# A change to a kernel

A Trainium2 kernel in Tile for eight cores. Each change is traced through the code before it is run; then its result is given, and at the end why.

## The inputs

From the reference program:

~~~python
kernel_name = 'mk_conv_attn_hybrid_d2_conv_nhwc384_0b9d5f'
~~~

The reference program's inputs, by name, type and shape, before any split over the cores:

~~~text
x: bfloat16 [8, 32, 32, 384]
L0_conv_qkv_w: bfloat16 [384, 1152]
L0_conv_qkv_b: bfloat16 [1152]
L0_conv_proj_w: bfloat16 [384, 384]
L0_conv_proj_b: bfloat16 [384]
L0_conv_rel_pos_h: bfloat16 [63, 64]
L0_conv_rel_pos_w: bfloat16 [63, 64]
L1_attn_Wq: bfloat16 [384, 384]
L1_attn_Wk: bfloat16 [384, 384]
L1_attn_Wv: bfloat16 [384, 384]
L1_attn_Wo: bfloat16 [384, 384]
L1_attn_bo: bfloat16 [384]
L1_ffn_c_fc_1: bfloat16 [1536, 32]
L1_ffn_c_fc_2: bfloat16 [1, 12]
L1_ffn_c_proj_1: bfloat16 [32, 1536]
L1_ffn_c_proj_2: bfloat16 [12, 1]
~~~

## The kernel

This version passes the check below.

~~~python
import numpy as np
from contextlib import ExitStack
from concourse import bass, mybir
BF = mybir.dt.bfloat16
F32 = mybir.dt.float32
ACT = mybir.ActivationFunctionType
ALU = mybir.AluOpType
ET = mybir.EngineType
T = 1024
C = 384
NS = 8
NH = 6
SCALE = 0.125
def input_shard_spec():
    return {"x": (("core_a", "core_b", "hbm"), None, None, None)}
class Sched:
    def __init__(self, kinds):
        self.ops, self.kinds = [], kinds
        self.slots = {k: [0.0] * n for k, n in kinds.items()}
        self.held = {}
        self.nrel, self.relt = {}, {}
    def preheld(self, kind, idx, key):
        self.slots[kind][idx] = None
        self.held.setdefault(key, []).append((kind, idx))
    def op(self, eng, fn, deps=(), acq=(), rel=(), t=0.0, tbl=None):
        o = dict(eng=eng, fn=fn, deps=[d for d in deps if d is not None], acq=acq, rel=rel, t=t, tbl=tbl,
                 i=len(self.ops), end=None)
        self.ops.append(o)
        for r in rel:
            self.nrel[r] = self.nrel.get(r, 0) + 1
        return o
    def run(self, window=60.0):
        free, table = {}, None
        todo = list(self.ops)
        while todo:
            cands = []
            for o in todo:
                if any(d["end"] is None for d in o["deps"]):
                    continue
                t, ok = o["t"], True
                for kind, _ in o["acq"]:
                    fr = [x for x in self.slots[kind] if x is not None]
                    if not fr:
                        ok = False
                        break
                    t = max(t, min(fr))
                if not ok:
                    continue
                best = None
                for e, d in o["eng"].items():
                    st = t
                    for p in o["deps"]:
                        st = max(st, p["end"] + (180 if p["on"] != e else (0 if e in ("PE", "ACT") else 60)))
                    st = max(st, free.get(e, 0.0))
                    if o["tbl"] and e == "ACT" and table and table != o["tbl"]:
                        st += 1283
                    if best is None or st + d < best[0] + best[2]:
                        best = (st, e, d)
                cands.append((best[0], o, best))
                if len(cands) > 150:
                    break
            assert cands, "scheduler is stuck"
            lo = min(c[0] for c in cands)
            st, o, (_, e, d) = min((c for c in cands if c[0] <= lo + window), key=lambda c: c[1]["i"])
            for kind, key in o["acq"]:
                sl = self.slots[kind]
                i = min((j for j in range(len(sl)) if sl[j] is not None), key=lambda j: sl[j])
                sl[i] = None
                self.held.setdefault(key, []).insert(0, (kind, i))
            o["on"], o["end"] = e, st + d
            free[e] = st + d
            if o["tbl"] and e == "ACT":
                table = o["tbl"]
            o["fn"](e)
            for r in o["rel"]:
                self.nrel[r] -= 1
                self.relt[r] = max(self.relt.get(r, 0.0), o["end"])
                if self.nrel[r] == 0:
                    for kind, i in self.held[r]:
                        self.slots[kind][i] = self.relt[r] + 180
            todo.remove(o)
    def slot(self, key):
        return self.held[key][0][1]
def kernel(tc, ins, outs):
    nc = tc.nc
    out = outs[0]
    with ExitStack() as es:
        pool = lambda name, bufs=1, **kw: es.enter_context(tc.tile_pool(name=name, bufs=bufs, **kw))
        cst, per = pool("cst"), pool("per")
        psp = pool("psp", 1, space=bass.MemoryType.PSUM)
        S = Sched({"S": 2, "g": 4, "pT": 2, "p1": 4, "aT": 4, "xn": 3, "ty": 2, "to": 2, "hT": 2})
        qk1 = per.tile([128, 3, 2, T], BF, name="qk1")
        ao = per.tile([128, NS, C], BF, name="ao")
        x1 = per.tile([128, NS, C], F32, name="x1")
        x_sb = per.tile([128, NS, C], BF, name="x_sb")
        rbuf = per.tile([128, 2, NS, NH], F32, name="rbuf")
        vaug = per.tile([128, NS, NH, 65], BF, name="vaug")
        aug = per.tile([128, 2, NH, T], BF, name="aug")
        qaug, kaug = aug[:, 0], aug[:, 1]
        misc = per.tile([128, 12288], BF, name="misc")
        xT = misc[:, 0:3072].rearrange("p (k t) -> p k t", k=3)
        xn1T = xT
        wqkv = misc[:, 3072:6528].rearrange("p (k n) -> p k n", k=3)
        fc1 = misc[:, 6528:6912].rearrange("p (f a) -> p f a", f=12)
        pj1 = misc[0:32, 6912:8448]
        gmat = misc[:, 8448:9600].rearrange("p (k n) -> p k n", k=3)
        evs = [aug[:, i].rearrange("p h t -> p (h t)").rearrange("p (r s f) -> p r s f", r=8, s=2) for i in range(2)]
        evs += [misc[:, i * 6144:(i + 1) * 6144].rearrange("p (r s f) -> p r s f", r=8, s=2) for i in range(2)]
        pT = [per.tile([128, NS, T], BF, name=f"pT{i}") for i in range(2)]
        p1 = [pT[i // 2][:, (i % 2) * 4:(i % 2) * 4 + 4, :].rearrange("p a b -> p (a b)")
              .rearrange("p (r n) -> p r n", r=2) for i in range(4)]
        aTb = [per.tile([128, 3, 128], BF, name=f"aT{i}") for i in range(4)]
        xnb = [per.tile([128, C], BF, name=f"xn{i}") for i in range(3)]
        tyb = [per.tile([128, 32, 12], F32, name=f"ty{i}") for i in range(2)]
        tob = [per.tile([128, 32, 12], F32, name=f"to{i}") for i in range(2)]
        hTb = [per.tile([128, 12, 256], BF, name=f"hT{i}") for i in range(2)]
        obs = [per.tile([128, 2, C], BF, name=f"ob{i}") for i in range(4)]
        xv = ins["x"][:, :, :, :].rearrange("b h w c -> (b h w) c").rearrange("(s p) c -> p s c", p=128)
        ident = cst.tile([128, 128], BF, name="ident")
        idn = np.eye(128, dtype=np.float32)
        ii = np.arange(C)
        gm = (ii[:, None] // 12 == ii[None, :] // 12).astype(np.float32)
        r, tok = np.arange(64), np.arange(T)
        oh = np.where(r[:, None] < 32, tok[None, :] // 32 == 31 - r[:, None],
                      tok[None, :] % 32 == 63 - r[:, None]).astype(np.float32)
        import ml_dtypes
        idn, gm, oh = (a.astype(ml_dtypes.bfloat16) for a in (idn, gm, oh))
        cid = nc.inline_tensor(idn, name="c_ident")
        cgm = nc.inline_tensor(gm, name="c_gmat")
        coh = nc.inline_tensor(oh, name="c_onehot")
        nc.sync.dma_start(out=x_sb[:, 0:4, :], in_=xv[:, 0:4, :])
        nc.scalar.dma_start(out=ident[:], in_=cid[:, :])
        nc.scalar.dma_start(out=x_sb[:, 4:8, :], in_=xv[:, 4:8, :])
        relhw = per.tile([63, 2, 2, 64], BF, name="relhw")
        qkb = per.tile([128, 3, 3], BF, name="qkb")
        nc.sync.dma_start(out=gmat[:], in_=cgm.rearrange("(k p) n -> p k n", p=128))
        wv_ = ins["L0_conv_qkv_w"].rearrange("(k p) n -> p k n", p=128)
        nc.sync.dma_start(out=wqkv[:, :, 0:2 * C], in_=wv_[:, :, 0:2 * C])
        with nc.allow_non_contiguous_dma(reason="small bias"):
            nc.sync.dma_start(out=qkb[:].rearrange("p w t -> p (w t)"),
                              in_=ins["L0_conv_qkv_b"].rearrange("(j p) -> p j", p=128))
        for i, nme in enumerate(("L0_conv_rel_pos_h", "L0_conv_rel_pos_w")):
            nc.sync.dma_start(out=relhw[:, i, :, :], in_=ins[nme][:, :].unsqueeze(1).to_broadcast([63, 2, 64]))
        kv = kaug.rearrange("p (h two) t -> p h two t", two=2)
        for par in range(2):
            rows = slice(64, 128) if par == 0 else slice(0, 64)
            for hh in ((0, 1), (1, 3)):
                nc.sync.dma_start(out=kv[rows, hh[0]:hh[1], par, :],
                                  in_=coh[:, :].unsqueeze(1).to_broadcast([64, hh[1] - hh[0], T]))
        def bcast(name, ap, n):
            t = cst.tile([128, n], BF, name="b_" + name)
            nc.sync.dma_start(out=t[:], in_=ap.unsqueeze(0).to_broadcast([128, n]))
            return t
        def load_w(name):
            t = cst.tile([128, 3, C], BF, name="w_" + name)
            nc.sync.dma_start(out=t[:], in_=ins[name].rearrange("(k p) n -> p k n", p=128))
            return t
        vb = bcast("vb", ins["L0_conv_qkv_b"][2 * C:3 * C], C)
        nc.sync.dma_start(out=wqkv[:, :, 2 * C:], in_=wv_[:, :, 2 * C:])
        pb = bcast("pb", ins["L0_conv_proj_b"][:], C)
        wp0 = load_w("L0_conv_proj_w")
        wq1 = load_w("L1_attn_Wq")
        wk1 = load_w("L1_attn_Wk")
        wv1 = load_w("L1_attn_Wv")
        wo1 = load_w("L1_attn_Wo")
        bo1 = bcast("bo", ins["L1_attn_bo"][:], C)
        c2 = bcast("c2", ins["L1_ffn_c_fc_2"].rearrange("a b -> (a b)"), 12)
        p2 = bcast("p2", ins["L1_ffn_c_proj_2"].rearrange("a b -> (a b)"), 12)
        nc.sync.dma_start(out=fc1[:], in_=ins["L1_ffn_c_fc_1"].rearrange("(f p) a -> p f a", p=128))
        nc.sync.dma_start(out=pj1[:], in_=ins["L1_ffn_c_proj_1"][:, :])
        es.enter_context(tc.manual_schedule(engines={ET.PE, ET.Activation, ET.DVE, ET.Pool}))
        mhalf = cst.tile([128, 8], F32, name="mhalf")
        nc.gpsimd.memset(mhalf[:], -0.5)
        nc.gpsimd.memset(vaug[:, :, :, 64:65], 1.0)
        dummy = cst.tile([128, 1], F32, name="dummy")
        nc.scalar.activation(out=dummy[:], in_=mhalf[:, 0:1], func=ACT.Exp)
        op = S.op
        G = lambda key: [("g", key)]
        PT = {}
        def ps(kind, key, shape, dt):
            i = S.slot(key)
            shp = [128, 1024] if kind == "S" else [128, 512]
            t = psp.tile(shape, dt, name=f"{kind}{i}", tag=f"{kind}{i}")
            PT[key] = t
            return t
        def eng(e):
            return {"DVE": nc.vector, "Pool": nc.gpsimd}[e]
        def copy(e, o, i):
            if e == "ACT":
                nc.scalar.copy(out=o, in_=i)
            else:
                eng(e).tensor_copy(out=o, in_=i)
        small = lambda name, shape, dt=F32: cst.tile(shape, dt, name=name)
        st = small("st", [128, 3, 2, 6])
        nrm = {}
        bns = []
        for hf in range(2):
            for k in range(3):
                key = ("tr", k, hf)
                def f(e, k=k, hf=hf, key=key):
                    pt = ps("g", key, [128, 512], BF)
                    for j in range(4):
                        s = hf * 4 + j
                        nc.tensor.transpose(pt[:, j * 128:(j + 1) * 128], x_sb[:, s, k * 128:(k + 1) * 128], ident[:])
                a = op({"PE": 430}, f, acq=G(key), t=3400.0 + 1100 * hf)
                b = op({"ACT": 478}, lambda e, k=k, hf=hf, key=key: copy(e, xT[:, k, hf * 512:(hf + 1) * 512], PT[key][:]),
                       deps=[a], rel=[key])
                bns.append(op({"DVE": 602}, lambda e, k=k, hf=hf: nc.vector.bn_stats(
                    out=st[:, k, hf, :], in_=xT[:, k, hf * 512:(hf + 1) * 512]), deps=[b]))
        mvx = small("mvx", [128, 3, 3])
        hi, lo = small("hi", [128, 3, 3], BF), small("lo", [128, 3, 3], BF)
        def f_agg(e):
            for k in range(3):
                nc.vector.bn_aggr(out=mvx[:, k, 0:2], in_=st[:, k, :, :].rearrange("p a b -> p (a b)"))
            nc.vector.tensor_mul(mvx[:, :, 2], mvx[:, :, 0], mvx[:, :, 0])
            nc.vector.tensor_copy(out=hi[:], in_=mvx[:])
            nc.vector.tensor_tensor(out=lo[:], in0=mvx[:], in1=hi[:], op=ALU.subtract)
        agg = op({"DVE": 900}, f_agg, deps=bns)
        def warmup(name, n, cols, deps):
            def f(e):
                pt = ps("S", name, [128, 1024], F32)
                for j in range(n):
                    nc.tensor.matmul(pt[:, 0:cols], lhsT=xT[:, 0, 0:128], rhs=xT[:, 0, 0:cols], start=True, stop=True)
            a = op({"PE": n * cols / 1.2}, f, deps=deps, acq=[("S", name)])
            op({"ACT": 70}, lambda e: nc.scalar.copy(out=dummy[:], in_=PT[name][:, 0:1]), deps=[a], rel=[name])
            return a
        w0 = warmup("warm0", 5, 512, bns[4:5])
        def f_gst(e):
            gst = ps("g", "gst", [128, 3, 3], F32)
            for m in range(3):
                ks = [k for k in range(3) if abs(k - m) < 2]
                mms = [(k, q) for q in (hi, lo) for k in ks]
                for n, (k, q) in enumerate(mms):
                    nc.tensor.matmul(gst[:, m, :], lhsT=gmat[:, k, m * 128:(m + 1) * 128], rhs=q[:, k, :],
                                     start=(n == 0), stop=(n == len(mms) - 1))
        gst_ = op({"PE": 350}, f_gst, deps=[agg], acq=G("gst"))
        gs = small("gs", [128, 3])
        gv = small("gv", [128, 3])
        gu = small("gu", [128, 3])
        def f_gs(e):
            g = PT["gst"]
            nc.vector.tensor_scalar(out=gs[:], in0=g[:, :, 0], scalar1=1.0 / 12, scalar2=None, op0=ALU.mult)
            nc.vector.reduce_sum(out=gv[:], in_=g[:, :, 1:3], axis=mybir.AxisListType.X)
            nc.vector.tensor_mul(gu[:], gs[:], gs[:])
            nc.vector.scalar_tensor_tensor(out=gv[:], in0=gv[:], scalar=1.0 / 12, in1=gu[:], op0=ALU.mult,
                                           op1=ALU.subtract)
            nc.vector.tensor_scalar(out=gv[:], in0=gv[:], scalar1=0.0, scalar2=1e-5, op0=ALU.max, op1=ALU.add)
        a = op({"DVE": 700}, f_gs, deps=[gst_], rel=["gst"])
        a = op({"Pool": 824}, lambda e: nc.gpsimd.tensor_tensor(out=gv[:], in0=gv[:], in1=mhalf[:, 0:3], op=ALU.pow),
               deps=[a])
        warmup("warm1", 4, 512, [gst_])
        for hf in range(2):
            for k in range(3):
                def f(e, k=k, hf=hf):
                    v = xT[:, k, hf * 512:(hf + 1) * 512]
                    eng(e).tensor_scalar(out=v, in0=v, scalar1=gs[:, k:k + 1], scalar2=gv[:, k:k + 1],
                                         op0=ALU.subtract, op1=ALU.mult)
                nrm[k, hf] = op({"DVE": 320}, f, deps=[a])
        nh = lambda hf: [nrm[k, hf] for k in range(3)]
        relT = small("relT", [128, 2, 63], BF)
        bqk = small("bqk", [128, 2, 3])
        rt = []
        for i in range(2):
            def f(e, i=i):
                pt = ps("g", ("rt", i), [128, 64], BF)
                nc.tensor.transpose(pt[:, 0:63], relhw[:, i, :, :].rearrange("p a c -> p (a c)"), ident[0:63, 0:63])
            a = op({"PE": 60}, f, acq=G(("rt", i)), t=6500.0)
            rt.append(op({"ACT": 110}, lambda e, i=i: copy(e, relT[:, i, :], PT["rt", i][:, 0:63]),
                         deps=[a], rel=[("rt", i)]))
        def f_bq(e):
            nc.gpsimd.tensor_copy(out=bqk[:], in_=qkb[:, 0:2, :])
            nc.gpsimd.tensor_scalar(out=bqk[:, 1, :], in0=bqk[:, 1, :], scalar1=SCALE, scalar2=None, op0=ALU.mult)
        bq = op({"Pool": 300}, f_bq, t=7000.0)
        QE = {}
        def qk0(hp, w, hf):
            fs = slice(hf * 512, (hf + 1) * 512)
            key = ("qk", hp, w, hf)
            def f(e):
                p = ps("g", key, [128, 512], F32)
                for k in range(3):
                    nc.tensor.matmul(p[:], lhsT=wqkv[:, k, w * C + hp * 128:w * C + (hp + 1) * 128],
                                     rhs=xT[:, k, fs], start=(k == 0), stop=(k == 2))
            a = op({"PE": 800}, f, deps=nh(hf), acq=G(key))
            dst = qaug if w == 0 else kaug
            sc = 1.0 if w == 0 else SCALE
            def g(e):
                for par in range(2):
                    rr = slice(64 * par, 64 * par + 64)
                    o, i, b = dst[rr, 2 * hp + par, fs], PT[key][rr], bqk[rr, w, hp:hp + 1]
                    if e == "ACT":
                        nc.scalar.activation(out=o, in_=i, func=ACT.Identity, bias=b, scale=sc)
                    else:
                        nc.vector.tensor_scalar(out=o, in0=i, scalar1=sc, scalar2=b, op0=ALU.mult, op1=ALU.add)
            opts = {"DVE": 1316, "ACT": 1142} if hp == 0 else {"DVE": 1316}
            QE[hp, w, hf] = op(opts, g, deps=[a, bq], rel=[key])
        RE = {}
        def rel0(hp, hf, mid=None):
            keys = [("rel", hp, hf, par) for par in range(2)]
            prev, b0 = [], hf * 512
            for half in range(2):
                def f(e, half=half):
                    if half == 0:
                        for k in keys:
                            ps("g", k, [128, 512], F32)
                    for i in range(16):
                        for par in range(2):
                            rows = slice(64 * par, 64 * par + 64)
                            q = qaug[rows, 2 * hp + par, :]
                            p0 = 64 * (1 - par)
                            t = PT[keys[par]]
                            if i % 2 == 0:
                                h = 8 * half + i // 2
                                cs = slice(h * 32, h * 32 + 32)
                                nc.tensor.matmul(t[p0:p0 + 32, cs], lhsT=relT[rows, 0, hf * 16 + h:hf * 16 + h + 32],
                                                 rhs=q[:, b0 + h * 32:b0 + h * 32 + 32])
                            w = 16 * half + i
                            nc.tensor.matmul(t[p0 + 32:p0 + 64, bass.ds(w, 16, step=32)],
                                             lhsT=relT[rows, 1, w:w + 32], rhs=q[:, bass.ds(b0 + w, 16, step=32)])
                deps = [QE[hp, 0, hf]] + rt
                acq = [("g", k) for k in keys] if half == 0 else ()
                if half and mid:
                    mid()
                prev = [op({"PE": 640}, f, deps=deps + prev, acq=acq)]
            for par in range(2):
                def g(e, par=par):
                    p0 = 64 * (1 - par)
                    copy(e, qaug[p0:p0 + 64, 2 * hp + par, b0:b0 + 512], PT[keys[par]][p0:p0 + 64, :])
                opts = {"DVE": 598, "ACT": 478} if hp == 0 else {"DVE": 598}
                RE[2 * hp + par, hf] = op(opts, g, deps=prev, rel=[keys[par]])
        VE = {}
        def v0(s):
            key = ("v0", s)
            def f(e):
                p = ps("g", key, [128, C], F32)
                for k in range(3):
                    nc.tensor.matmul(p[:], lhsT=xT[:, k, s * 128:(s + 1) * 128], rhs=wqkv[:, k, 2 * C:],
                                     start=(k == 0), stop=(k == 2))
            a = op({"PE": 600}, f, deps=nh(s // 4), acq=G(key))
            VE[s] = op({"DVE": 469}, lambda e: nc.vector.tensor_tensor(
                out=vaug[:, s, :, 0:64], in0=PT[key][:].rearrange("p (h d) -> p h d", h=NH),
                in1=vb[:].rearrange("p (h d) -> p h d", h=NH), op=ALU.add), deps=[a], rel=[key])
        EX = {}
        def s0(h, kt):
            key = ("s0", h, kt)
            def f(e):
                p = ps("S", key, [128, T], F32)
                for hf in range(2):
                    nc.tensor.matmul(p[:, hf * 512:(hf + 1) * 512], lhsT=kaug[:, h, kt * 128:(kt + 1) * 128],
                                     rhs=qaug[:, h, hf * 512:(hf + 1) * 512], start=True, stop=True)
            deps = [QE[h // 2, w, hf] for w in range(2) for hf in range(2)] + [RE[h, hf] for hf in range(2)]
            a = op({"PE": 540}, f, deps=deps, acq=[("S", key)])
            EX[h, kt] = op({"ACT": 920}, lambda e: nc.scalar.activation(
                out=pT[S.slot(("pT", h))][:, kt, :], in_=PT[key][:], func=ACT.Exp), deps=[a, EX.get((h, 0))],
                acq=[("pT", ("pT", h))] if kt == 0 else (), rel=[key], tbl="exp")
        PN = {}
        def pv0(h, s):
            g, j = divmod(s, 4)
            key = ("po", h, g)
            def f(e):
                if j == 0:
                    ps("g", key, [128, 4, 65], F32)
                pt = pT[S.slot(("pT", h))]
                for kt in range(NS):
                    nc.tensor.matmul(PT[key][:, j, :], lhsT=pt[:, kt, s * 128:(s + 1) * 128], rhs=vaug[:, kt, h, :],
                                     start=(kt == 0), stop=(kt == NS - 1))
            deps = [EX[h, kt] for kt in range(NS)] + [VE[i] for i in range(NS)] + ([PN[h, s - 1]] if j else [])
            rel = [("pT", h)]
            PN[h, s] = op({"PE": 270}, f, deps=deps, acq=G(key) if j == 0 else (), rel=rel)
            if j == 3:
                def n(e):
                    po = PT[key]
                    rz = rbuf[:, 0, g * 4:(g + 1) * 4, h:h + 1]
                    nc.vector.reciprocal(rz, po[:, :, 64:65])
                    nc.vector.tensor_tensor(out=ao[:, g * 4:(g + 1) * 4, h * 64:(h + 1) * 64], in0=po[:, :, 0:64],
                                            in1=rz.to_broadcast([128, 4, 64]), op=ALU.mult)
                PN[h, "n", g] = op({"DVE": 560}, n, deps=[PN[h, s]], rel=[key])
        fc1T = small("fc1T", [32, 12, 128], BF)
        pj1T = small("pj1T", [128, 12, 32], BF)
        PREP = []
        def prep(g):
            key = ("prep", g)
            if g < 3:
                def f(e):
                    pt = ps("g", key, [32, 512], BF)
                    for j in range(4):
                        nc.tensor.transpose(pt[:, j * 128:(j + 1) * 128], fc1[:, g * 4 + j, :], ident[:])
                o = lambda: fc1T[:, g * 4:(g + 1) * 4, :].rearrange("p a b -> p (a b)")
            else:
                def f(e):
                    pt = ps("g", key, [128, 12 * 32], BF)
                    for i in range(12):
                        nc.tensor.transpose(pt[:, i * 32:(i + 1) * 32], pj1[:, i * 128:(i + 1) * 128], ident[0:32, 0:32])
                o = lambda: pj1T[:].rearrange("p a b -> p (a b)")
            a = op({"PE": 300}, f, acq=G(key), t=25000.0)
            PREP.append(op({"DVE": 330}, lambda e: copy(e, o(), PT[key][:]), deps=[a], rel=[key]))
        qk0(0, 0, 0)
        qk0(0, 0, 1)
        rel0(0, 0, lambda: qk0(0, 1, 0))
        v0(0)
        rel0(0, 1, lambda: qk0(0, 1, 1))
        v0(1)
        X1 = {}
        for h in range(NH):
            hp, par = divmod(h, 2)
            for kt in range(NS):
                s0(h, kt)
                if h == 0 and kt < 6:
                    v0(kt + 2)
                if h > 0:
                    pv0(h - 1, kt)
                if par == 0 and hp < 2 and kt in (1, 3, 5, 7):
                    qk0(hp + 1, *divmod((kt - 1) // 2, 2))
                if par == 1 and hp < 2 and kt in (0, 3):
                    rel0(hp + 1, kt // 3)
                if h == 4 and kt % 2 == 0:
                    prep(kt // 2)
                if h == 2:
                    X1[kt] = op({"Pool": 864}, lambda e, s=kt: nc.gpsimd.tensor_tensor(
                        out=x1[:, s, :], in0=x_sb[:, s, :], in1=pb[:], op=ALU.add), t=15000.0)
        for s in range(NS):
            pv0(NH - 1, s)
        def tpose(src, deps, name, dst=None, dkeys=()):
            key = ("t", name)
            def f(e):
                pt = ps("g", key, [128, 3, 128], BF)
                for k in range(3):
                    nc.tensor.transpose(pt[:, k, :], src(k), ident[:])
            a = op({"PE": 230}, f, deps=deps, acq=G(key), rel=dkeys)
            return op({"ACT": 371, "DVE": 280}, lambda e: copy(e, dst(), PT[key][:]), deps=[a], rel=[key],
                      acq=[("aT", ("aT", name))] if dst is None else ())
        def tao(s, deps, name):
            key, k2 = ("t", name), ("aT", name)
            def f(e):
                pt = ps("g", key, [128, 3, 128], BF)
                for k in range(3):
                    nc.tensor.transpose(pt[:, k, :], ao[:, s, k * 128:(k + 1) * 128], ident[:])
            a = op({"PE": 230}, f, deps=deps, acq=G(key))
            return op({"ACT": 371, "DVE": 280}, lambda e: copy(e, aTb[S.slot(k2)][:], PT[key][:]), deps=[a],
                      acq=[("aT", k2)], rel=[key])
        def proj(s, wt, deps, name):
            key, k2 = ("pj", name), ("aT", name)
            def f(e):
                p = ps("g", key, [128, C], F32)
                for k in range(3):
                    nc.tensor.matmul(p[:], lhsT=aTb[S.slot(k2)][:, k, :], rhs=wt[:, k, :], start=(k == 0), stop=(k == 2))
            a = op({"PE": 600}, f, deps=deps, acq=G(key), rel=[k2])
            return op({"DVE": 469}, lambda e: nc.vector.tensor_tensor(
                out=x1[:, s, :], in0=PT[key][:], in1=x1[:, s, :], op=ALU.add), deps=[a], rel=[key])
        def ln_stats(s, dep, name):
            mvs, stt, rs = small("mv" + name, [128, 2]), small("st" + name, [128, 6]), small("rs" + name, [128, 1])
            def f(e):
                nc.vector.bn_stats(out=stt[:], in_=x1[:, s, :])
                nc.vector.bn_aggr(out=mvs[:], in_=stt[:])
            a = op({"DVE": 700}, f, deps=[dep])
            def g(e):
                nc.gpsimd.tensor_scalar(out=rs[:], in0=mvs[:, 1:2], scalar1=1e-5, scalar2=None, op0=ALU.add)
                nc.gpsimd.tensor_tensor(out=rs[:], in0=rs[:], in1=mhalf[:, 0:1], op=ALU.pow)
            return mvs, rs, a, op({"Pool": 780}, g, deps=[a])
        TX, QK, V1, BO = {}, {}, {}, {}
        def a_unit(s):
            g = s // 4
            a = tao(s, [PN[h, "n", g] for h in range(NH)], f"a{s}")
            a = proj(s, wp0, [a, X1[s]], f"a{s}")
            mvs, rs, b, c = ln_stats(s, a, f"1_{s}")
            k2 = ("xn", s)
            def f(e):
                nc.vector.tensor_scalar(out=xnb[S.slot(k2)][:], in0=x1[:, s, :], scalar1=mvs[:, 0:1],
                                        scalar2=rs[:, 0:1], op0=ALU.subtract, op1=ALU.mult)
            d = op({"DVE": 400}, f, deps=[c], acq=[("xn", k2)])
            BO[s] = op({"Pool": 864}, lambda e: nc.gpsimd.tensor_tensor(out=x1[:, s, :], in0=x1[:, s, :], in1=bo1[:],
                                                                      op=ALU.add), deps=[d])
            key = ("tx", s)
            def f2(e):
                pt = ps("g", key, [128, 3, 128], BF)
                for k in range(3):
                    nc.tensor.transpose(pt[:, k, :], xnb[S.slot(k2)][:, k * 128:(k + 1) * 128], ident[:])
            a = op({"PE": 230}, f2, deps=[d], acq=G(key), rel=[k2])
            TX[s] = op({"ACT": 371, "DVE": 280}, lambda e: copy(e, xn1T[:, :, s * 128:(s + 1) * 128], PT[key][:]),
                       deps=[a], rel=[key])
        def qkv1(c):
            ts = slice(c * 256, (c + 1) * 256)
            for hp in range(3):
                key = ("q1", c, hp)
                def f(e, hp=hp, key=key):
                    p = ps("g", key, [128, 2, 256], F32)
                    for w, wt in enumerate((wq1, wk1)):
                        for k in range(3):
                            nc.tensor.matmul(p[:, w, :], lhsT=wt[:, k, hp * 128:(hp + 1) * 128], rhs=xn1T[:, k, ts],
                                             start=(k == 0), stop=(k == 2))
                a = op({"PE": 800}, f, deps=[TX[2 * c], TX[2 * c + 1]], acq=G(key))
                QK[c, hp] = op({"ACT": 478, "DVE": 598}, lambda e, hp=hp, key=key: copy(e, qk1[:, hp, :, ts], PT[key][:]),
                               deps=[a], rel=[key])
            for s in (2 * c, 2 * c + 1):
                key = ("v1", s)
                def f(e, s=s, key=key):
                    p = ps("g", key, [128, C], F32)
                    for k in range(3):
                        nc.tensor.matmul(p[:], lhsT=xn1T[:, k, s * 128:(s + 1) * 128], rhs=wv1[:, k, :],
                                         start=(k == 0), stop=(k == 2))
                a = op({"PE": 600}, f, deps=[TX[s]], acq=G(key))
                V1[s] = op({"ACT": 371, "DVE": 469}, lambda e, s=s, key=key: copy(
                    e, vaug[:, s, :, 0:64], PT[key][:].rearrange("p (h d) -> p h d", h=NH)),
                    deps=[a, PN[NH - 1, 7]], rel=[key])
        N1, EXL = {}, {}
        def attn1(c, hp):
            pk = ("p1", c, hp)
            nk = 2 * c + 2
            exs = []
            for j in range(c + 1):
                key = ("s1", c, hp, j)
                last = j == c
                w = 384 if last else 512
                def f(e, j=j, key=key, last=last):
                    p = ps("S", key, [128, 2, 512], F32)
                    for i in range(2):
                        kt = 2 * j + i
                        n, q0 = (128, c * 256 + 128) if last and i == 1 else (256, c * 256)
                        for par in range(2):
                            pr = slice(64 * par, 64 * par + 64)
                            nc.tensor.matmul(p[:, par, i * 256:i * 256 + n],
                                             lhsT=qk1[pr, hp, 1, kt * 128:(kt + 1) * 128],
                                             rhs=qk1[pr, hp, 0, q0:q0 + n], start=True, stop=True)
                a = op({"PE": 340}, f, deps=[QK[c, hp], QK[j, hp]], acq=[("S", key)])
                exs.append(op({"ACT": 920 if not last else 710}, lambda e, j=j, key=key, w=w: nc.scalar.activation(
                    out=p1[S.slot(pk)][:, :, j * 512:j * 512 + w], in_=PT[key][:, :, 0:w], func=ACT.Exp, scale=SCALE),
                    deps=[a] + exs[:1], acq=[("p1", pk)] if j == 0 else (), rel=[key], tbl="exp"))
            def fm(e):
                for par in range(2):
                    dg = p1[S.slot(pk)][:, par, c * 512:c * 512 + 512].rearrange("p (a b) -> p a b", a=2)[:, :, 0:128]
                    nc.gpsimd.affine_select(out=dg, in_=dg, compare_op=ALU.is_ge, fill=0.0, base=0,
                                            pattern=[[0, 2], [1, 128]], channel_multiplier=-1)
            m = op({"Pool": 720}, fm, deps=exs[-1:])
            key = ("po1", c, hp)
            def fp(e, first, lo, hi):
                if first:
                    ps("g", key, [128, 2, 2, 65], F32)
                po, pt = PT[key], p1[S.slot(pk)]
                for par in range(2):
                    for i in range(2):
                        n = 2 * c + i + 1
                        for kt in range(lo, min(n, hi)):
                            off = kt * 256 + (128 if (i == 1 and kt < 2 * c + 1) else 0)
                            nc.tensor.matmul(po[:, i, par, :], lhsT=pt[:, par, off:off + 128],
                                             rhs=vaug[:, kt, 2 * hp + par, :], start=first and (par, i, kt) == (0, 0, 0),
                                             stop=(par, i, kt) == (1, 1, nk - 1))
            vd = [V1[s] for s in range(nk)]
            if c:
                a = op({"PE": 34 * 8 * c}, lambda e: fp(e, True, 0, 2 * c), deps=exs[:-1] + vd, acq=G(key))
                a = op({"PE": 204}, lambda e: fp(e, False, 2 * c, nk), deps=[a, m], rel=[pk])
            else:
                a = op({"PE": 204}, lambda e: fp(e, True, 0, nk), deps=[m] + vd, acq=G(key), rel=[pk])
            EXL[c, hp] = exs[-1]
            def fn(e):
                po = PT[key]
                rz = rbuf[:, 1, 2 * c:2 * c + 2, 2 * hp:2 * hp + 2]
                nc.vector.reciprocal(rz, po[:, :, :, 64])
                nc.vector.tensor_tensor(
                    out=ao[:, 2 * c:2 * c + 2, hp * 128:(hp + 1) * 128].rearrange("p s (a d) -> p s a d", a=2),
                    in0=po[:, :, :, 0:64], in1=rz.unsqueeze(3).to_broadcast([128, 2, 2, 64]), op=ALU.mult)
            N1[c, hp] = op({"DVE": 560}, fn, deps=[a], rel=[key])
        c2s = small("c2s", [128, 1])
        wok = small("wok", [128, 3, 32], BF)
        wokf = small("wokf", [128, 3, 32])
        YP = {}
        def wk(k):
            ky = ("ty", "w", k)
            a = op({"Pool": 864}, lambda e: nc.gpsimd.tensor_tensor(
                out=tyb[S.slot(ky)][:], in0=wo1[:, k, :].rearrange("p (a b) -> p a b", b=12),
                in1=c2[:].unsqueeze(1).to_broadcast([128, 32, 12]), op=ALU.mult), acq=[("ty", ky)], t=30000.0)
            a = op({"DVE": 469}, lambda e: nc.vector.reduce_sum(
                out=wokf[:, k, :], in_=tyb[S.slot(ky)][:], axis=mybir.AxisListType.X), deps=[a], rel=[ky])
            YP["w", k] = op({"Pool": 150}, lambda e: nc.gpsimd.tensor_copy(out=wok[:, k, :], in_=wokf[:, k, :]), deps=[a])
        def y_pre(s):
            ky = ("ty", s)
            y = small(f"y{s}", [128, 32])
            ym = op({"Pool": 864, "DVE": 469}, lambda e: eng(e).tensor_tensor(
                out=tyb[S.slot(ky)][:], in0=x1[:, s, :].rearrange("p (a b) -> p a b", b=12),
                in1=c2[:].unsqueeze(1).to_broadcast([128, 32, 12]), op=ALU.mult), deps=[BO[s]], acq=[("ty", ky)])
            YP[s] = op({"DVE": 469}, lambda e: nc.vector.reduce_sum(out=y[:], in_=tyb[S.slot(ky)][:],
                                                                 axis=mybir.AxisListType.X), deps=[ym], rel=[ky])
            YP["t", s] = y
        C2S = op({"DVE": 90}, lambda e: nc.vector.reduce_sum(out=c2s[:], in_=c2[:], axis=mybir.AxisListType.X), t=16000.0)
        ov = out.rearrange("r h w c -> r (h w) c")
        HD = lambda c: [EXL[2, 2]] if c < 2 else [EXL[3, 2]]
        def ffn(c):
            ybs, yops = [], []
            for s in (2 * c, 2 * c + 1):
                a = tao(s, [N1[c, hp] for hp in range(3)], f"d{s}")
                key, k2 = ("pj", f"d{s}"), ("aT", f"d{s}")
                kq = ("yq", s)
                y, mc = YP["t", s], small(f"mc{s}", [128, 1])
                def f(e, key=key, kq=kq, k2=k2):
                    p = ps("g", key, [128, C], F32)
                    q = ps("g", kq, [128, 32], F32)
                    for k in range(3):
                        nc.tensor.matmul(p[:], lhsT=aTb[S.slot(k2)][:, k, :], rhs=wo1[:, k, :],
                                         start=(k == 0), stop=(k == 2))
                    for k in range(3):
                        nc.tensor.matmul(q[:], lhsT=aTb[S.slot(k2)][:, k, :], rhs=wok[:, k, :],
                                         start=(k == 0), stop=(k == 2))
                a = op({"PE": 680}, f, deps=[a, BO[s]] + [YP["w", k] for k in range(3)], acq=[("g", key), ("g", kq)],
                       rel=[k2])
                yq = op({"DVE": 110}, lambda e, y=y, kq=kq: nc.vector.tensor_tensor(
                    out=y[:], in0=PT[kq][:], in1=y[:], op=ALU.add), deps=[a, YP[s]], rel=[kq])
                a = op({"DVE": 469}, lambda e, s=s, key=key: nc.vector.tensor_tensor(
                    out=x1[:, s, :], in0=PT[key][:], in1=x1[:, s, :], op=ALU.add), deps=[a, YP[s]], rel=[key])
                mvs, rs, b, r_ = ln_stats(s, a, f"2_{s}")
                yb = small(f"yb{s}", [128, 32], BF)
                def f(e, y=y, mc=mc, rs=rs, yb=yb, mvs=mvs):
                    nc.vector.tensor_mul(mc[:], mvs[:, 0:1], c2s[:])
                    nc.vector.tensor_scalar(out=yb[:], in0=y[:], scalar1=mc[:, 0:1], scalar2=rs[:, 0:1],
                                            op0=ALU.subtract, op1=ALU.mult)
                yops.append(op({"DVE": 340}, f, deps=[yq, r_, C2S]))
                ybs.append(yb)
            key = ("ty", "p", c)
            yT = small(f"yT{c}", [32, 256], BF)
            def f(e, key=key):
                pt = ps("g", key, [32, 256], BF)
                for i in range(2):
                    nc.tensor.transpose(pt[:, i * 128:(i + 1) * 128], ybs[i][:], ident[:])
            a = op({"PE": 140}, f, deps=yops, acq=G(key))
            yt = op({"DVE": 200}, lambda e, key=key: copy(e, yT[:], PT[key][:]), deps=[a], rel=[key])
            kh = ("hT", c)
            hs = []
            for g in range(3):
                key = ("h", c, g)
                def f(e, g=g, key=key):
                    ph = ps("S", key, [128, 4, 256], F32)
                    for j in range(4):
                        nc.tensor.matmul(ph[:, j, :], lhsT=fc1T[:, g * 4 + j, :], rhs=yT[:], start=True, stop=True)
                a = op({"PE": 540}, f, deps=[yt] + PREP + HD(c), acq=[("S", key)])
                hs.append(op({"ACT": 920}, lambda e, g=g, key=key: nc.scalar.activation(
                    out=hTb[S.slot(kh)][:, g * 4:(g + 1) * 4, :], in_=PT[key][:], func=ACT.Gelu), deps=[a] + hs[:1],
                    acq=[("hT", kh)] if g == 0 else (), rel=[key], tbl="gelu"))
            fin = []
            for i in range(2):
                s = 2 * c + i
                key, kt_ = ("z", s), ("to", s)
                z = small(f"z{s}", [128, 32])
                def f(e, i=i, key=key):
                    pz = ps("g", key, [128, 32], F32)
                    for q in range(12):
                        nc.tensor.matmul(pz[:], lhsT=hTb[S.slot(kh)][:, q, i * 128:(i + 1) * 128], rhs=pj1T[:, q, :],
                                         start=(q == 0), stop=(q == 11))
                a = op({"PE": 310}, f, deps=hs, acq=G(key), rel=[kh])
                a = op({"DVE": 100, "ACT": 90}, lambda e, z=z, key=key: copy(e, z[:], PT[key][:]), deps=[a], rel=[key])
                a = op({"Pool": 864, "DVE": 469}, lambda e, z=z, kt_=kt_: eng(e).tensor_tensor(
                    out=tob[S.slot(kt_)][:], in0=z[:].unsqueeze(2).to_broadcast([128, 32, 12]),
                    in1=p2[:].unsqueeze(1).to_broadcast([128, 32, 12]), op=ALU.mult), deps=[a], acq=[("to", kt_)])
                fin.append(op({"Pool": 864, "DVE": 469}, lambda e, s=s, i=i, kt_=kt_: eng(e).tensor_tensor(
                    out=obs[c][:, i, :], in0=tob[S.slot(kt_)][:].rearrange("p a b -> p (a b)"), in1=x1[:, s, :],
                    op=ALU.add), deps=[a], rel=[kt_]))
            def f(e):
                ev = evs[c]
                with tc.collective(replica_groups=[list(range(8))], shared_outs=[ev], sems=1) as cc:
                    (recv,) = cc.sems
                    inc = cc.remote_dma_broadcast_einops(ev, obs[c][:], remote_sem=recv, repeat="R p s f -> S p R s f")
                    cc.wait_inc(recv, inc, acquire=[ev])
                for i in range(2):
                    r0 = c * 256 + i * 128
                    for g in range(2):
                        nc.sync.dma_start(
                            out=ov[4 * g:4 * g + 4, r0:r0 + 128, :].rearrange("r p c -> p r c"),
                            in_=ev[:, 4 * g:4 * g + 4, i, :])
            op({"Pool": 100}, f, deps=fin)
        for k in range(3):
            wk(k)
        for i in range(4):
            S.preheld("p1", i, ("pT", 4 + i // 2))
        for c in range(4):
            a_unit(2 * c)
            a_unit(2 * c + 1)
            qkv1(c)
            for hp in range(3):
                attn1(c, hp)
            for s in (2 * c, 2 * c + 1):
                y_pre(s)
        for c in range(4):
            ffn(c)
        S.run()
~~~

## The check

Each version is built for the chip and then run in the instruction-level simulator with its race detector on. The run must end, and the outputs must be finite and agree with the reference within bounds. A version can fail by a data race, a semaphore race, a deadlock, NaN or inf, wrong values, a read of memory that it has not written, or a refusal by the build. The simulator fills memory that was never written with NaN and refuses most reads of bytes that still belong to an earlier tile. Tile gives a tile its slot at its first write; tiles of one tag take their slots in the order in which the code first writes them, while other ready work may be reordered; a deadlock over slots is found when the kernel is built.

## Change 1, to the kernel above

~~~diff
--- before.py
+++ after.py
@@ -1,6 +1,8 @@
 import numpy as np
 from contextlib import ExitStack
 from concourse import bass, mybir
+from concourse.kernels.custom_comms.operand import get_peer_info
+from concourse.libnrt import ArmIdentity
 BF = mybir.dt.bfloat16
 F32 = mybir.dt.float32
 ACT = mybir.ActivationFunctionType
@@ -581,6 +583,8 @@
             YP["t", s] = y
         C2S = op({"DVE": 90}, lambda e: nc.vector.reduce_sum(out=c2s[:], in_=c2[:], axis=mybir.AxisListType.X), t=16000.0)
         ov = out.rearrange("r h w c -> r (h w) c")
+        CC, FIRST = [], 0
+        PA = {ArmIdentity(k, n=128).logical: ArmIdentity(k, n=128).pa for k in range(128)}
         HD = lambda c: [EXL[2, 2]] if c < 2 else [EXL[3, 2]]
         def ffn(c):
             ybs, yops = [], []
@@ -652,16 +656,30 @@
                     op=ALU.add), deps=[a], rel=[kt_]))
             def f(e):
                 ev = evs[c]
-                with tc.collective(replica_groups=[list(range(8))], shared_outs=[ev], sems=1) as cc:
-                    (recv,) = cc.sems
-                    inc = cc.remote_dma_broadcast_einops(ev, obs[c][:], remote_sem=recv, repeat="R p s f -> S p R s f")
-                    cc.wait_inc(recv, inc, acquire=[ev])
+                if not CC:
+                    CC.append(es.enter_context(tc.collective(replica_groups=[list(range(8))], shared_outs=evs, sems=4)))
+                cc = CC[0]
+                recv = cc.sems[c]
+                for arm in tc.SwitchCoreId([ET.Pool], n=128):
+                    rank = arm.logical % 8
+                    base = arm.logical - rank
+                    if rank:
+                        to = get_peer_info(arm.pa, PA[base])
+                        cc.remote_dma(ev[:, rank], obs[c][:], remote_sem=recv, pid=to.peer_pid,
+                                      routing_id=to.peer_routing_id, dma_engine_mask=to.peer_dma_mask)
+                    else:
+                        total = sum(get_peer_info(PA[base + q], arm.pa).peer_dma_mask.bit_count()
+                                    for q in range(1, 8))
+                        if c == FIRST:
+                            cc.wait_entry_barrier(synchronizes=[ev])
+                        cc.wait_inc(recv, total, acquire=[ev])
                 for i in range(2):
                     r0 = c * 256 + i * 128
-                    for g in range(2):
+                    nc.sync.dma_start(out=ov[0, r0:r0 + 128, :], in_=obs[c][:, i, :])
+                    for lo, hi in ((1, 4), (4, 8)):
                         nc.sync.dma_start(
-                            out=ov[4 * g:4 * g + 4, r0:r0 + 128, :].rearrange("r p c -> p r c"),
-                            in_=ev[:, 4 * g:4 * g + 4, i, :])
+                            out=ov[lo:hi, r0:r0 + 128, :].rearrange("r p c -> p r c"),
+                            in_=ev[:, lo:hi, i, :])
             op({"Pool": 100}, f, deps=fin)
         for k in range(3):
             wk(k)
~~~

### Trace

1. Hunks in order.
- Imports: `get_peer_info`, `ArmIdentity`. No buffer touched.
- Before `ffn`: the list `CC`, the constant `FIRST = 0`, and `PA`, a map from logical to physical identity for 128 cores.
- In `f` of `ffn(c)`: four collectives with one semaphore each become one collective with `shared_outs=evs, sems=4`. The broadcast becomes a Pool switch: ranks 1 to 7 send `obs[c]` to `ev[:, rank]` of rank 0, and rank 0 waits on `cc.sems[c]`.
- Output DMAs: `ov[0]` now comes from `obs[c]`, and `ov[1:4]` and `ov[4:8]` come from `ev`.

2. Shapes. `ev` is viewed as `p (r s f)` with r=8, s=2, f=384, which is 6144 columns. `ev[:, rank]` is [128, 2, 384], and so is `obs[c]`, in BF16 on both sides. The element counts match at 768 per partition. For rank 1 the columns are 768 to 1535, and for rank 7 they are 5376 to 6143. Slots 1 to 7 are disjoint. Slot 0 is neither written remotely nor read, because `ov[0]` takes rank 0's own `obs`. The output `ov[lo:hi, r0:r0+128]` rearranged to p r c matches `ev[:, lo:hi, i, :]`: 3 ranks, then 4 ranks, 7 in all plus one. For c=0, i=0, r0=0; for c=3, i=1, r0=896, ending at 1024. All rows are covered on rank 0.

3. Does one semaphore receive increments of two chunks? `recv = cc.sems[c]` gives c=0..3 separate semaphores, four of four. The wait is for the sum over q=1..7 of the bits in each sender's engine mask, and the senders pass the same mask through `dma_engine_mask=to.peer_dma_mask`. The pair is called in the same direction on both sides: `get_peer_info(arm.pa, PA[base])` by sender q and `get_peer_info(PA[base + q], arm.pa)` by rank 0. The Trainium skill's DMA page says that each participating engine's last descriptor adds one strongly ordered increment after that engine's data, and that only the full count means that all data landed. A full total therefore covers all seven blocks. That one remote increment is posted per mask bit is the reading the code needs; the helper's body is not printed.

4. Can a send arrive while rank 0 still uses the bytes? `evs[0]` and `evs[1]` are `aug`, whose last readers are the `s0` matmuls. `evs[2]` and `evs[3]` are `misc`, which holds `xT`, `wqkv`, `fc1`, `pj1` and `gmat`. The collective now opens once, at the first `f`, with all four shared, so the readiness it announces must cover the uses of `misc` too. The late users are `prep` (`fc1`, `pj1`), which `hs` names through `PREP`, and `qkv1(3)`, which reads `xn1T`, that is `misc[:, 0:3072]`.
Is `qkv1(3)` emitted before the first `f`? `f` depends on `fin`, which depends on `hs`, which depends on `HD(0) = [EXL[2, 2]]`, not on any op of chunk 3. So no dependency forces it. Priority does favour it: `a_unit(6)`, `a_unit(7)` and `qkv1(3)` have lower indices than every op of `ffn`, they need only the layer-0 `PN` results and `X1`, and `run` takes the lowest index within 60 of the earliest start. Their PE and DVE work fits beside the exponentials of `attn1(2)`. After `EXL[2, 2]`, chunk 0 still needs three GELU groups of 920, two `z` groups and the Pool or DVE products. On each sender, chunk 2's send comes only after its own `HD(2) = [EXL[3, 2]]`, which itself requires its own `QK[3, 2]`; that alone does not order rank 0's `qkv1(3)`. The V1 matmuls of 6 and 7 have lower indices than that attention. The hazard closes by a wide margin in the modelled order.

5. Is the entry barrier placed on the right pass? Rank 0 never sends, so it calls `cc.wait_entry_barrier(synchronizes=[ev])` when `c == FIRST`, which is c=0. Would another chunk run `f` first? Chunks 0 and 1 share the condition `EXL[2, 2]`, but chunk 0 has the lower index at every op and shares the S slots, so its GELUs and `fin` come first. Chunks 2 and 3 wait for a later exponential. On the first trip `CC` is empty and opens; on trips 1 to 3 it is reused. The receive wait at c=1..3 is `wait_inc(recv, total, acquire=[ev])`, on a distinct semaphore. How a sender's `remote_dma` honours the barrier is inside the collective helper and not printed.

6. Lifetime. `es.enter_context` enters the collective after every pool and the manual schedule, so it is left before them, after `S.run()`. `obs[c]` is one buffer per chunk and is written once, so no later write meets the outgoing read. `nc.sync` reading `obs` beside the send is read with read.

7. The Pool switch. `SwitchCoreId([ET.Pool], n=128)` makes arms on `arm.logical % 8`; rank 0's arm waits and the others send. Ranks 1 to 7 do not wait for `recv`. No cycle appears in the printed lines.

8. What do ranks 1 to 7 store? Their `ov[0]` receives their own block, and `ov[1:8]` receives their local `ev`, which nobody sent to. For c=0 that is old `aug`, finite but meaningless. For c=3, `evs[3]` is `misc[:, 6144:12288]`, and `gmat` ends at 9600, offset 3456 of the view, so the second half of slot 4 and all of slots 5 to 7 were never written there. `pj1` also fills only partitions 0 to 31. These cores would copy NaN into their own `out`. Whether this fails depends on whose `out` is compared. The check text says only "the outputs", and the file states an `input_shard_spec` and none for outputs. On rank 0 every slot that is read is written: slots 1 to 7 by senders before the wait, and slot 0 bypassed.

9. Forecast. The riskiest new access is the store from `ev` on cores other than rank 0: certain to be meaningless there, and NaN for chunk 3, if those copies are examined. On rank 0 it is closed by `cc.wait_inc(recv, total, acquire=[ev])`, with `ov[0]` fed from `obs[c]`. The structure gathers the whole result to rank 0 only, so a comparison of that core's output should succeed. A comparison of every core would show NaN. The line that decides is not printed. The collected output on rank 0 is complete and ordered, so a pass is forecast narrowly.

Verdict before the run: it passes the check (chance of passing: 54 in 100).

### Result

The version read memory that it had not written, or went out of bounds.

~~~text
concourse.bass_interp.WorkerFailure: Worker process crashed during simulation: 2 (exit code 1), 3 (exit code 1), 4 (exit code 1), 5 (exit code 1), 6 (exit code 1), 7 (exit code 1), 8 (exit code 1)
Worker 2 raised RuntimeError: Attempt to read data for sbuf tensor misc_110 (id: 13) accessed memory that's partially uninitialized
(The other workers' errors are in this exception's `raised`, and on stderr.)
~~~

## Trying a fix

Step 8 found this fault. `misc_110` is `misc`, which carries `evs[3]`. Workers 2 to 8 match ranks 1 to 7, whose unconditional stores read slots that nobody sent. The stores belong in rank 0's arm, on the Pool engine that the switch names. The `ov[0]` store has the same slip and moves too.

~~~diff
--- before.py
+++ after.py
@@ -674,11 +674,11 @@
                             cc.wait_entry_barrier(synchronizes=[ev])
                         cc.wait_inc(recv, total, acquire=[ev])
-                for i in range(2):
-                    r0 = c * 256 + i * 128
-                    nc.sync.dma_start(out=ov[0, r0:r0 + 128, :], in_=obs[c][:, i, :])
-                    for lo, hi in ((1, 4), (4, 8)):
-                        nc.sync.dma_start(
-                            out=ov[lo:hi, r0:r0 + 128, :].rearrange("r p c -> p r c"),
-                            in_=ev[:, lo:hi, i, :])
+                        for i in range(2):
+                            r0 = c * 256 + i * 128
+                            nc.gpsimd.dma_start(out=ov[0, r0:r0 + 128, :], in_=obs[c][:, i, :])
+                            for lo, hi in ((1, 4), (4, 8)):
+                                nc.gpsimd.dma_start(
+                                    out=ov[lo:hi, r0:r0 + 128, :].rearrange("r p c -> p r c"),
+                                    in_=ev[:, lo:hi, i, :])
             op({"Pool": 100}, f, deps=fin)
         for k in range(3):
~~~

Ranks 1 to 7 no longer read `ev`, and rank 0 reads only slots 1 to 7 after its arm's count. Its Pool queue may now stand at a store until the seven senders finish, but they never wait for a later step of rank 0, so no cycle shows. The risks are a comparison of every core's `out`, DMAs inside the arm being refused, and a count or race that the crash hid. Chance of passing: 62 in 100.

The patched version passed the check.

The run confirms that no core but rank 0 has to store from `ev`; the patched version was not run on a chip. The patch cures the fault and keeps the gather to rank 0. It gives up the `nc.sync` queue for these stores: rank 0's Pool may stand at them before later chunks' Pool work. The `ov[0]` store does not have the same fault: it reads `obs[c]`, which every core has written. Left common to all cores, it would only put each sender's own block in its own `ov[0]`. Moving it was not tested alone, so its need is not proven.

## Why change 1 failed

The stated check decides: memory that was never written may as a rule not be read. Before the change the broadcast filled all eight slots of `ev` on every core, and `acquire=[ev]` held the stores until it had. Afterwards only rank 0 receives, and on the others the join merely pads the count. By the code, a chip would only copy stale bytes into blocks that the patched version leaves unwritten. Chip run: not run.

The trace in hindsight. Step 8 reached the place, then misjudged it: "Whether this fails depends on whose `out` is compared." The printed check makes the read itself a failure, whoever's output is compared, so step 9's "The line that decides is not printed" is false. Step 8 also put the weight on slots 4 to 7, though slots 1 and 2, columns 6912 to 8447 of `misc`, are read by the `ov[1:4]` stores, each issued before the `ov[4:8]` store of the same `i`, and are bare on partitions 32 to 127.

Step 7's "rank 0's arm waits" is wrong as well for the count of `recv` in the version traced. `cc.wait_inc(recv, total, acquire=[ev])` holds no engine; rank 0's later accesses to `ev` wait. The stores on ranks 1 to 7 run for another reason: their arms announce no count, and the join supplies it.

Step 9's doubt about the other cores' outputs did not decide the case: the patched version leaves them unwritten by these stores, and it passed.

To carry over. When a broadcast becomes a gather to one core but the stores after the switch stay common to all cores, check on each non-receiving core that every byte of the receive buffer those stores read was written earlier, partition ranges included. A store's read of unwritten SBUF memory fails this check even where the stored result is never compared.
